# A change to a kernel

A Trainium2 kernel in Tile for eight cores. Each change is traced through the code before it is run; then its result is given, and at the end why.

## The reference

~~~python
import numpy as np
import jax
import jax.numpy as jnp
def _softmax(x, axis=-1):
    return jax.nn.softmax(x, axis=axis)
def _gelu(x):
    return jax.nn.gelu(x, approximate=True)
def _silu(x):
    return jax.nn.silu(x)
def _sigmoid(x):
    return jax.nn.sigmoid(x)
def _layernorm(x, axis=-1, eps=1e-05):
    m = jnp.mean(x, axis=axis, keepdims=True)
    v = jnp.var(x, axis=axis, keepdims=True)
    return (x - m) / jnp.sqrt(v + eps)
def _scatter_add(tgt, idx, src, axis=0):
    return tgt.at[idx].add(src)
def _segment_sum(src, seg, n):
    return jax.ops.segment_sum(src, seg, n)
kernel_name = 'mk_adj_resnorm_d2_adj_r2_8fed75'
def setup_float32(seed: int=0):
    np.random.seed(seed)
    _w = jnp.asarray
    def _rec_inputs():
        import jax
        import jax.numpy as jnp
        _gk = jax.random.key(0)
        x = -0.0005207 + 1.001 * jax.random.normal(jax.random.fold_in(_gk, 1), (8192, 128), jnp.float32)
        _a = jax.random.bernoulli(jax.random.fold_in(_gk, 2), 0.000976562, (8192, 8192))
        _a = jnp.logical_or(_a, jnp.eye(8192, dtype=bool))
        _af = _a.astype(jnp.float32)
        _af = _af * jax.random.uniform(jax.random.fold_in(_gk, 3), (8192, 8192), jnp.float32, 0.05, 1)
        adj = _af
        return (x, adj)
    x, adj = _rec_inputs()
    def _L0_gnn_setup():
        import jax, jax.numpy as jnp
        import numpy as np
        IN_DIM = 128
        OUT_DIM = 128
        N = 8192
        key = jax.random.key(0)
        k_x, k_adj, k_w, k_b = jax.random.split(key, 4)
        x = jax.random.normal(k_x, (N, IN_DIM), dtype=jnp.float32)
        adj = jax.random.uniform(k_adj, (N, N), dtype=jnp.float32)
        bound = 1.0 / np.sqrt(2 * IN_DIM)
        W = jax.random.uniform(k_w, (OUT_DIM, 2 * IN_DIM), dtype=jnp.float32, minval=-bound, maxval=bound)
        b = jax.random.uniform(k_b, (OUT_DIM,), dtype=jnp.float32, minval=-bound, maxval=bound)
        return {'x': x, 'adj': adj, 'W': W, 'b': b}
    _L0_gnn_all = _L0_gnn_setup()
    _L0_gnn_in = {k: v for k, v in _L0_gnn_all.items() if k in ('W', 'b')}
    del _L0_gnn_all
    def _L1_gnn_setup():
        import jax, jax.numpy as jnp
        import numpy as np
        ALPHA = 0.1
        N, F = (8192, 128)
        key = jax.random.key(0)
        k1, k2, k3 = jax.random.split(key, 3)
        x = jax.random.normal(k1, (N, F), dtype=jnp.float32)
        adj = jax.random.uniform(k2, (N, N), dtype=jnp.float32)
        h = jax.random.normal(k3, (N, F), dtype=jnp.float32)
        return {'x': x, 'adj': adj, 'h': h}
    _L1_gnn_all = _L1_gnn_setup()
    _L1_gnn_in = {k: v for k, v in _L1_gnn_all.items() if k in ('h',)}
    del _L1_gnn_all
    return {'x': x, 'adj': adj, 'L0_gnn_W': _L0_gnn_in['W'], 'L0_gnn_b': _L0_gnn_in['b'], 'L1_gnn_h': _L1_gnn_in['h']}
def reference_float32(x, adj, L0_gnn_W, L0_gnn_b, L1_gnn_h):
    import jax
    import jax.numpy as jnp
    def _L0_gnn_ref(x, adj, W, b):
        import jax, jax.numpy as jnp
        import numpy as np
        IN_DIM = 128
        OUT_DIM = 128
        N = 8192
        h_N = jnp.matmul(adj, x)
        h_cat = jnp.concatenate([x, h_N], axis=-1)
        out = jnp.maximum(jnp.einsum('nd,od->no', h_cat, W) + b, 0.0)
        return out
    def _L1_gnn_ref(x, adj, h):
        import jax, jax.numpy as jnp
        import numpy as np
        ALPHA = 0.1
        N, F = (8192, 128)
        return (1.0 - ALPHA) * (adj @ x) + ALPHA * h
    x = _layernorm(x + _L0_gnn_ref(x, adj, L0_gnn_W, L0_gnn_b), axis=-1)
    x = _layernorm(x + _L1_gnn_ref(x, adj, L1_gnn_h), axis=-1)
    return x
_drawn_inputs = setup_float32
def setup_float32(seed=0):
    import zlib
    import numpy as np
    out = dict(_drawn_inputs(seed))
    spreads = {}
    factors = {}
    for name, (base, spread) in spreads.items():
        noise = np.random.default_rng([zlib.crc32(name.encode()), seed]).standard_normal(out[name].shape)
        drawn = base * np.exp(spread * noise) if base else spread * noise
        out[name] = jnp.asarray(drawn.astype(out[name].dtype))
    for name, factor in factors.items():
        out[name] = (out[name] * factor).astype(out[name].dtype)
    return out
def setup_inputs():
    return {k: jnp.asarray(v).astype(jnp.bfloat16) for k, v in setup_float32(0).items()}
def reference(**inputs):
    out = reference_float32(**{k: v.astype(jnp.float32) for k, v in inputs.items()})
    return jax.tree.map(lambda v: v.astype(jnp.bfloat16), out)
~~~

## The kernel

This version passes the check below.

~~~python
from collections import deque
from contextlib import ExitStack
from concourse import bass, mybir
from concourse.masks import make_identity
FP = mybir.dt.float32
BF = mybir.dt.bfloat16
ALU = mybir.AluOpType
ACT = mybir.ActivationFunctionType
ENG = mybir.EngineType
GROUPS = [list(range(8))]
EPS = 1e-5
FINAL = ((0, 0), (0, 1), (2, 0), (2, 1))
NCH = 4
L1_PER_PIECE = 6
PREFETCH = 4
X1_LAG = 4
def input_shard_spec():
    return {
        "adj": (("core_a", "core_b", "hbm"), None),
        "L1_gnn_h": (("core_a", "core_b", "hbm"), None),
    }
def kernel(tc, ins, outs):
    nc = tc.nc
    x, adj, W, b, h = (ins[k] for k in ("x", "adj", "L0_gnn_W", "L0_gnn_b", "L1_gnn_h"))
    out = outs[0]
    pid = nc.sync.partition_id()
    with (
        tc.sbuf_pool(name="const", bufs=1) as cpool,
        tc.sbuf_pool(name="wk", bufs=2) as wk,
        tc.psum_pool(name="pacc", bufs=1) as pacc,
        tc.manual_schedule(engines={ENG.PE, ENG.DVE, ENG.Activation, ENG.SP, ENG.Pool}),
    ):
        idb = cpool.tile([128, 128], BF, name="idb")
        make_identity(nc, idb[:])
        ones = cpool.tile([1, 128], BF, name="ones")
        nc.gpsimd.memset(ones[:], 1.0)
        epst = cpool.tile([128, 1], FP, name="epst")
        nc.gpsimd.memset(epst[:], EPS)
        warm = cpool.tile([128, 1], FP, name="warm")
        nc.scalar.activation(warm[:], epst[:], ACT.Sqrt, bias=epst[:])
        wsb = cpool.tile([128, 256], BF, name="wsb")
        bsb = cpool.tile([1, 128], BF, name="bsb")
        xown = cpool.tile([128, 8, 128], BF, name="xown")
        hsb = cpool.tile([128, 8, 128], BF, name="hsb")
        wT = cpool.tile([128, 2, 128], BF, name="wT")
        xT = cpool.tile([128, 8, 128], BF, name="xT")
        adjT = [cpool.tile([128, 32, 256], FP, name=f"adjT{c}") for c in range(NCH)]
        x1all = [cpool.tile([128, 8, 2, 128], BF, name=f"x1all{c}") for c in range(NCH)]
        x1t = cpool.tile([128, 8, 128], FP, name="x1t")
        adjv = adj[:, :].rearrange("(c v q) (r g m) -> g q r c v m", c=32, v=8, g=4, m=256)
        xv = x[:, :].rearrange("(r p k) d -> p r (k d)", r=8, k=8)
        def slots(t, q):
            return t[:].rearrange("p (h k) d -> p k h d", h=2)[:, q]
        def evac(ps, name, scale):
            t = wk.tile([128, 2, 32, 4], BF, name=name)
            nc.scalar.mul(t[:], ps[:].rearrange("p (v2 h c) -> p h c v2", h=2, c=32), scale)
            return t[:].rearrange("p h c v -> p h (c v)")
        def ln_stats(y, n=2):
            st = wk.tile([128, n, 6], FP, name="st")
            mv = wk.tile([128, n, 2], FP, name="mv")
            rs = wk.tile([128, n, 1], FP, name="rs")
            for k in range(n):
                nc.vector.bn_stats(st[:, k, :], y[:, k, :])
            for k in range(n):
                nc.vector.bn_aggr(mv[:, k, :], st[:, k, :])
            nc.scalar.activation(rs[:], mv[:, :, 1:2], ACT.Sqrt, bias=epst[:])
            return mv, rs
        def ln_norm(y, mv, rs, dst, n=2):
            nc.vector.reciprocal(rs[:], rs[:])
            for k in range(n):
                nc.vector.tensor_scalar(dst[:, k, :], y[:, k, :], mv[:, k, 0:1], rs[:, k, 0:1],
                                        ALU.subtract, ALU.mult)
        acc = [pacc.tile([128, 256], FP, name=f"acc{c}") for c in range(NCH)]
        def mov(c, r, k):
            return adjT[c][:, r * 4 + k // 2, :].bitcast(BF).rearrange("p (i e) -> p e i", e=2)[:, k % 2, :]
        l1q = deque()
        def l1_unit(rc, kc):
            for r in range(8):
                for hh in range(2):
                    l1q.append((rc, kc, r, hh))
        def l1_run(n):
            while n and l1q:
                rc, kc, r, hh = l1q.popleft()
                nc.tensor.matmul(acc[rc][:], lhsT=x1all[kc][:, r, hh, :], rhs=mov(rc, r, kc + 4 * hh),
                                 start=(kc == 0 and r == 0 and hh == 0),
                                 stop=(kc == NCH - 2 and r == 7 and hh == 1))
                n -= 1
        st8 = {}
        def send(cc, i, every, mine):
            dst = every[:].rearrange("p r k d -> p r (k d)")
            inc = cc.remote_dma_broadcast_einops(dst, mine[:].rearrange("p k d -> p (k d)"),
                                                 remote_sem=cc.sems[i], repeat="R p f -> S p R f")
            cc.wait_inc(cc.sems[i], inc, acquire=[dst])
        def epi_w(c, hT):
            wp = pacc.tile([128, 2, 128], FP, name="wp", tag="misc", bufs=2)
            for hh in range(2):
                nc.tensor.matmul(wp[:, hh, :], lhsT=xT[:, c + 4 * hh, :], rhs=wT[:, 0, :], start=True, stop=False)
                nc.tensor.matmul(wp[:, hh, :], lhsT=ones[:], rhs=bsb[:], start=False, stop=False)
                nc.tensor.matmul(wp[:, hh, :], lhsT=hT[:, hh, :], rhs=wT[:, 1, :], start=False, stop=True)
            st8["wp"] = wp
        def epi_a(c):
            y = wk.tile([128, 2, 128], FP, name="y")
            nc.vector.scalar_tensor_tensor(y[:], st8["wp"][:], 0.0, slots(xown, c), ALU.max, ALU.add)
            st8["ln"] = (y, *ln_stats(y))
        def epi_b(c):
            x1 = wk.tile([128, 2, 128], BF, name="x1")
            ln_norm(*st8["ln"], x1)
            send(st8["cc"], c, x1all[c], x1)
            nc.gpsimd.tensor_add(slots(x1t, c), slots(x1t, c), x1[:])
        with (
            tc.sbuf_pool(name="xp", bufs=1) as xpool,
            tc.sbuf_pool(name="nat", bufs=6) as npool,
            tc.collective(replica_groups=GROUPS, shared_outs=[t[:] for t in x1all], sems=NCH) as cc,
        ):
            st8["cc"] = cc
            nats = deque()
            def load(n):
                if n >= 8 * NCH:
                    return
                c, r = n // 8, n % 8
                if c == 0:
                    nc.sync.dma_start(out=xall[:, r].rearrange("p k d -> p (k d)"), in_=xv[:, r, :])
                nt = npool.tile([128, 8, 256], BF, name="nat")
                for g in range(4):
                    (nc.gpsimd if g == 3 else nc.sync).dma_start(out=nt[32 * g:32 * g + 32], in_=adjv[g, c, r])
                nats.append(nt)
                if n == 3:
                    nc.sync.dma_start(out=wsb[:], in_=W[:, :])
                    nc.sync.dma_start(out=bsb[:], in_=b[:].unsqueeze(0))
                    nc.sync.dma_start(
                        out=xown[:].rearrange("p k d -> p (k d)"),
                        in_=x[bass.ds(pid * 1024, 1024), :].rearrange("(p k) d -> p (k d)", k=8))
                if n == 7:
                    nc.sync.dma_start(out=hsb[:].rearrange("p k d -> p (k d)"),
                                      in_=h[:, :].rearrange("(p k) d -> p (k d)", k=8))
            xall = xpool.tile([128, 8, 8, 128], BF, name="xall")
            for n in range(PREFETCH):
                load(n)
            for c in range(NCH):
                hps = pacc.tile([128, 256], FP, name="hps", tag="hps", bufs=2)
                for r in range(8):
                    load(c * 8 + r + PREFETCH)
                    nt = nats.popleft()
                    nc.vector.transpose(
                        adjT[c][:, r * 4:r * 4 + 4, :].rearrange("p s (v t) -> p v s t", t=32),
                        nt[:].bitcast(FP).rearrange("p v (t s) -> p v s t", s=4))
                    for k in range(8):
                        nc.tensor.matmul(hps[:], lhsT=xall[:, r, k, :], rhs=mov(c, r, k),
                                         start=(r == 0 and k == 0), stop=(r == 7 and k == 7))
                    if c == 0 and r == 4:
                        pw = pacc.tile([128, 4, 128], BF, name="pw", tag="misc", bufs=2)
                        for k in range(2):
                            nc.tensor.transpose(pw[:, k, :], wsb[:, k * 128:(k + 1) * 128], idb[:])
                        nc.scalar.copy(wT[:], pw[:, 0:2, :])
                        for gg in range(2):
                            px = pacc.tile([128, 4, 128], BF, name="px", tag="misc", bufs=2)
                            for k in range(4):
                                nc.tensor.transpose(px[:, k, :], xown[:, gg * 4 + k, :], idb[:])
                            nc.scalar.copy(xT[:, gg * 4:(gg + 1) * 4, :], px[:])
                    if c == 0 and r == 7:
                        nc.gpsimd.tensor_scalar(x1t[:], hsb[:], 0.1, None, ALU.mult)
                    if c > 0:
                        if r == 0:
                            epi_a(c - 1)
                            for kc in range(c - 1):
                                l1_unit(c - 1, kc)
                        if r == 1:
                            epi_b(c - 1)
                        if r == X1_LAG:
                            for rc in range(c):
                                l1_unit(rc, c - 1)
                        l1_run(L1_PER_PIECE)
                    if r == 7:
                        st8["hps"] = hps
                        hT = evac(hps, "hT", 1.0)
                        l1_run(4)
                        epi_w(c, hT)
            epi_a(NCH - 1)
            epi_b(NCH - 1)
            for kc in range(NCH - 1):
                l1_unit(NCH - 1, kc)
            l1_run(10000)
        with ExitStack() as ostack, tc.sbuf_pool(name="og", bufs=1) as opool:
            ov = out[:, :].rearrange("(r p k) d -> p r (k d)", r=8, k=8)
            kc = NCH - 1
            ogs = [opool.tile([128, 8, 2, 128], BF, name=f"og{gi}") for gi in range(len(FINAL))]
            cc = ostack.enter_context(tc.collective(replica_groups=GROUPS, shared_outs=[t[:] for t in ogs], sems=len(FINAL)))
            for gi, (q, hf) in enumerate(FINAL):
                oT = wk.tile([128, 2, 32, 4], BF, name="oT")
                for j in range(2):
                    rc = q + j
                    a = acc[rc][:].rearrange("p (v2 h c) -> p h v2 c", h=2, c=32)[:, hf]
                    for r in range(8):
                        for hh in range(2):
                            k = kc + 4 * hh
                            mv = adjT[rc][:, r * 4 + k // 2, :].bitcast(BF).rearrange(
                                "p (v2 h c e) -> p e h v2 c", h=2, c=32, e=2)[:, k % 2, hf]
                            nc.tensor.matmul(a, lhsT=x1all[kc][:, r, hh, :], rhs=mv,
                                             start=False, stop=True, skip_group_check=True)
                    nc.scalar.mul(oT[:, j], a.rearrange("p v c -> p c v"), 0.9)
                op = pacc.tile([128, 2, 128], BF, name="op", tag="misc", bufs=2)
                for j in range(2):
                    nc.tensor.transpose(op[:, j, :], oT[:, j].rearrange("p c v -> p (c v)"), idb[:])
                y = wk.tile([128, 2, 128], FP, name="y")
                k0 = q + 4 * hf
                nc.vector.tensor_add(y[:], op[:], x1t[:, k0:k0 + 2, :])
                mv, rs = ln_stats(y)
                o = wk.tile([128, 2, 128], BF, name="o")
                ln_norm(y, mv, rs, o)
                og = ogs[gi]
                send(cc, gi, og, o)
                nc.sync.dma_start(out=ov[:, :, k0 * 128:(k0 + 2) * 128], in_=og[:].rearrange("p r k d -> p r (k d)"))
~~~

## The check

Each version is built for the chip and then run in the instruction-level simulator with its race detector on. The run must end, and the outputs must be finite and agree with the reference within bounds. A version can fail by a data race, a semaphore race, a deadlock, NaN or inf, wrong values, a read of memory that it has not written, or a refusal by the build. The simulator fills memory that was never written with NaN and refuses most reads of bytes that still belong to an earlier tile. Tile gives a tile its slot at its first write; tiles of one tag take their slots in the order in which the code first writes them, while other ready work may be reordered; a deadlock over slots is found when the kernel is built. The race detector takes semaphore waits and drains, with what follows from them, as order. Queue order serves between TensorE's matmuls and transposes, except in the row-tile case below; on another engine it does not order a compute instruction's write after an earlier compute instruction's read, whatever the distance. It also counts as data races, when nothing orders them, two engines on one PSUM bank and 32-partition quadrant, reads included; two matmuls from different row tiles of one tiling mode into one bank and quadrant; and two Pool instructions in which different Q7 cores both read or both write the same 16 partitions, the cores being counted from each operand's start partition. A wait on an engine's compute instruction covers its earlier compute instructions. Most reads of SBUF or PSUM bytes last written under another tensor's name are refused, padding included.

## Change 1, to the kernel above

~~~diff
--- before.py
+++ after.py
@@ -9,21 +9,25 @@
 ENG = mybir.EngineType
 GROUPS = [list(range(8))]
 EPS = 1e-5
-FINAL = ((0, 0), (0, 1), (2, 0), (2, 1))
-NCH = 4
-L1_PER_PIECE = 6
+NQ = 8
+GR = ((0, 1), (2, 3), (4, 5), (6,), (7,))
+GOF = {q: (g, i) for g, qs in enumerate(GR) for i, q in enumerate(qs)}
+L1_PER_PIECE = 8
 PREFETCH = 4
-X1_LAG = 4
+X1_LAG = 5
+FILL = 12
 def input_shard_spec():
     return {
-        "adj": (("core_a", "core_b", "hbm"), None),
-        "L1_gnn_h": (("core_a", "core_b", "hbm"), None),
+        "adj": (("core_a", "core_b"), None),
+        "L1_gnn_h": (("core_a", "core_b"), None),
     }
 def kernel(tc, ins, outs):
     nc = tc.nc
     x, adj, W, b, h = (ins[k] for k in ("x", "adj", "L0_gnn_W", "L0_gnn_b", "L1_gnn_h"))
     out = outs[0]
     pid = nc.sync.partition_id()
+    blk = pid // 2
+    half = pid % 2
     with (
         tc.sbuf_pool(name="const", bufs=1) as cpool,
         tc.sbuf_pool(name="wk", bufs=2) as wk,
@@ -44,46 +48,46 @@
         hsb = cpool.tile([128, 8, 128], BF, name="hsb")
         wT = cpool.tile([128, 2, 128], BF, name="wT")
         xT = cpool.tile([128, 8, 128], BF, name="xT")
-        adjT = [cpool.tile([128, 32, 256], FP, name=f"adjT{c}") for c in range(NCH)]
-        x1all = [cpool.tile([128, 8, 2, 128], BF, name=f"x1all{c}") for c in range(NCH)]
+        adjT = [cpool.tile([128, 32, 128], FP, name=f"adjT{q}") for q in range(NQ)]
+        x1all = [cpool.tile([128, 8, len(qs), 128], BF, name=f"x1all{g}") for g, qs in enumerate(GR)]
         x1t = cpool.tile([128, 8, 128], FP, name="x1t")
-        adjv = adj[:, :].rearrange("(c v q) (r g m) -> g q r c v m", c=32, v=8, g=4, m=256)
-        xv = x[:, :].rearrange("(r p k) d -> p r (k d)", r=8, k=8)
-        def slots(t, q):
-            return t[:].rearrange("p (h k) d -> p k h d", h=2)[:, q]
-        def evac(ps, name, scale):
-            t = wk.tile([128, 2, 32, 4], BF, name=name)
-            nc.scalar.mul(t[:], ps[:].rearrange("p (v2 h c) -> p h c v2", h=2, c=32), scale)
-            return t[:].rearrange("p h c v -> p h (c v)")
-        def ln_stats(y, n=2):
-            st = wk.tile([128, n, 6], FP, name="st")
-            mv = wk.tile([128, n, 2], FP, name="mv")
-            rs = wk.tile([128, n, 1], FP, name="rs")
+        adjv = adj[:, :].rearrange("(p b k) (a g m) -> b k a g p m", p=128, b=2, a=4, g=4)
+        xv = x[:, :].rearrange("(a p k) d -> a p k d", a=4, k=16)
+        hv = h[:, :].rearrange("(p b k) d -> b p k d", b=2, k=8)
+        def ln_stats(y, n):
+            st = wk.tile([128, n, 6], FP, name=f"st{n}")
+            mv = wk.tile([128, n, 2], FP, name=f"mv{n}")
+            rs = wk.tile([128, n, 1], FP, name=f"rs{n}")
             for k in range(n):
                 nc.vector.bn_stats(st[:, k, :], y[:, k, :])
             for k in range(n):
                 nc.vector.bn_aggr(mv[:, k, :], st[:, k, :])
             nc.scalar.activation(rs[:], mv[:, :, 1:2], ACT.Sqrt, bias=epst[:])
             return mv, rs
-        def ln_norm(y, mv, rs, dst, n=2):
+        def ln_norm(y, mv, rs, dst, n):
             nc.vector.reciprocal(rs[:], rs[:])
             for k in range(n):
                 nc.vector.tensor_scalar(dst[:, k, :], y[:, k, :], mv[:, k, 0:1], rs[:, k, 0:1],
                                         ALU.subtract, ALU.mult)
-        acc = [pacc.tile([128, 256], FP, name=f"acc{c}") for c in range(NCH)]
-        def mov(c, r, k):
-            return adjT[c][:, r * 4 + k // 2, :].bitcast(BF).rearrange("p (i e) -> p e i", e=2)[:, k % 2, :]
+        acc = [pacc.tile([128, 4, 128], FP, name=f"acc{i}") for i in range(2)]
+        def blockT(q, a, kk):
+            return adjT[q][:, a * 8 + kk // 2, :].bitcast(BF).rearrange("p (i e) -> p e i", e=2)[:, kk % 2, :]
         l1q = deque()
-        def l1_unit(rc, kc):
-            for r in range(8):
-                for hh in range(2):
-                    l1q.append((rc, kc, r, hh))
+        todo = [(rc, kc) for rc in range(NQ) for kc in range(NQ)]
+        started, loaded, known = set(), set(), set()
+        def l1_more():
+            for u in list(todo):
+                if u[0] in loaded and u[1] in known:
+                    todo.remove(u)
+                    l1q.extend((*u, r) for r in range(8))
         def l1_run(n):
             while n and l1q:
-                rc, kc, r, hh = l1q.popleft()
-                nc.tensor.matmul(acc[rc][:], lhsT=x1all[kc][:, r, hh, :], rhs=mov(rc, r, kc + 4 * hh),
-                                 start=(kc == 0 and r == 0 and hh == 0),
-                                 stop=(kc == NCH - 2 and r == 7 and hh == 1))
+                rc, kc, r = l1q.popleft()
+                g, i = GOF[kc]
+                nc.tensor.matmul(acc[rc // 4][:, rc % 4, :], lhsT=blockT(rc, r // 2, 8 * (r % 2) + kc),
+                                 rhs=x1all[g][:, r, i, :], start=rc // 4 not in started,
+                                 stop=(kc == NQ - 1 and r == 7), skip_group_check=True)
+                started.add(rc // 4)
                 n -= 1
         st8 = {}
         def send(cc, i, every, mine):
@@ -91,122 +95,129 @@
             inc = cc.remote_dma_broadcast_einops(dst, mine[:].rearrange("p k d -> p (k d)"),
                                                  remote_sem=cc.sems[i], repeat="R p f -> S p R f")
             cc.wait_inc(cc.sems[i], inc, acquire=[dst])
-        def epi_w(c, hT):
-            wp = pacc.tile([128, 2, 128], FP, name="wp", tag="misc", bufs=2)
-            for hh in range(2):
-                nc.tensor.matmul(wp[:, hh, :], lhsT=xT[:, c + 4 * hh, :], rhs=wT[:, 0, :], start=True, stop=False)
-                nc.tensor.matmul(wp[:, hh, :], lhsT=ones[:], rhs=bsb[:], start=False, stop=False)
-                nc.tensor.matmul(wp[:, hh, :], lhsT=hT[:, hh, :], rhs=wT[:, 1, :], start=False, stop=True)
-            st8["wp"] = wp
-        def epi_a(c):
-            y = wk.tile([128, 2, 128], FP, name="y")
-            nc.vector.scalar_tensor_tensor(y[:], st8["wp"][:], 0.0, slots(xown, c), ALU.max, ALU.add)
-            st8["ln"] = (y, *ln_stats(y))
-        def epi_b(c):
-            x1 = wk.tile([128, 2, 128], BF, name="x1")
-            ln_norm(*st8["ln"], x1)
-            send(st8["cc"], c, x1all[c], x1)
-            nc.gpsimd.tensor_add(slots(x1t, c), slots(x1t, c), x1[:])
+        def epi_w(q, hT):
+            g, i = GOF[q]
+            if i == 0:
+                st8["wp"] = pacc.tile([128, 2, 128], FP, name="wp", tag="misc", bufs=2)
+            wp = st8["wp"]
+            nc.tensor.matmul(wp[:, i, :], lhsT=xT[:, q, :], rhs=wT[:, 0, :], start=True, stop=False)
+            nc.tensor.matmul(wp[:, i, :], lhsT=ones[:], rhs=bsb[:], start=False, stop=False)
+            nc.tensor.matmul(wp[:, i, :], lhsT=hT[:], rhs=wT[:, 1, :], start=False, stop=True)
+        def epi_a(g):
+            qs = GR[g]
+            n = len(qs)
+            y = wk.tile([128, n, 128], FP, name=f"y{n}")
+            nc.vector.scalar_tensor_tensor(y[:], st8["wp"][:, 0:n, :], 0.0, xown[:, qs[0]:qs[0] + n, :], ALU.max, ALU.add)
+            st8["ln"] = (y, *ln_stats(y, n))
+        def epi_b(g):
+            qs = GR[g]
+            n = len(qs)
+            x1 = wk.tile([128, n, 128], BF, name=f"x1{n}")
+            ln_norm(*st8["ln"], x1, n)
+            send(st8["cc"], g, x1all[g], x1)
+            sl = x1t[:, qs[0]:qs[0] + n, :]
+            nc.gpsimd.tensor_add(sl, sl, x1[:])
         with (
             tc.sbuf_pool(name="xp", bufs=1) as xpool,
             tc.sbuf_pool(name="nat", bufs=6) as npool,
-            tc.collective(replica_groups=GROUPS, shared_outs=[t[:] for t in x1all], sems=NCH) as cc,
+            tc.collective(replica_groups=GROUPS, shared_outs=[t[:] for t in x1all], sems=len(GR)) as cc,
         ):
             st8["cc"] = cc
             nats = deque()
             def load(n):
-                if n >= 8 * NCH:
+                if n >= 4 * NQ:
                     return
-                c, r = n // 8, n % 8
-                if c == 0:
-                    nc.sync.dma_start(out=xall[:, r].rearrange("p k d -> p (k d)"), in_=xv[:, r, :])
-                nt = npool.tile([128, 8, 256], BF, name="nat")
-                for g in range(4):
-                    (nc.gpsimd if g == 3 else nc.sync).dma_start(out=nt[32 * g:32 * g + 32], in_=adjv[g, c, r])
+                q, a = n // 4, n % 4
+                if q == 0:
+                    nc.sync.dma_start(out=xall[:, a].rearrange("p k d -> p (k d)"),
+                                      in_=xv[a].rearrange("p k d -> p (k d)"))
+                nt = npool.tile([128, 4, 512], BF, name="nat")
+                for g in range(2):
+                    nc.sync.dma_start(
+                        out=nt[64 * g:64 * g + 64],
+                        in_=adjv[bass.ds(half, 1), q, a, 2 * g:2 * g + 2].rearrange("b g (c v) m -> (b g) c v m", v=4))
                 nats.append(nt)
-                if n == 3:
+                if n == 2:
                     nc.sync.dma_start(out=wsb[:], in_=W[:, :])
                     nc.sync.dma_start(out=bsb[:], in_=b[:].unsqueeze(0))
                     nc.sync.dma_start(
                         out=xown[:].rearrange("p k d -> p (k d)"),
-                        in_=x[bass.ds(pid * 1024, 1024), :].rearrange("(p k) d -> p (k d)", k=8))
-                if n == 7:
+                        in_=x[bass.ds(blk * 2048, 2048), :].rearrange("(p b k) d -> b p (k d)", b=2, k=8)[bass.ds(half, 1)]
+                        .rearrange("b p f -> p (b f)"))
+                if n == 5:
                     nc.sync.dma_start(out=hsb[:].rearrange("p k d -> p (k d)"),
-                                      in_=h[:, :].rearrange("(p k) d -> p (k d)", k=8))
-            xall = xpool.tile([128, 8, 8, 128], BF, name="xall")
+                                      in_=hv[bass.ds(half, 1)].rearrange("b p k d -> p (b k d)"))
+            xall = xpool.tile([128, 4, 16, 128], BF, name="xall")
             for n in range(PREFETCH):
                 load(n)
-            for c in range(NCH):
-                hps = pacc.tile([128, 256], FP, name="hps", tag="hps", bufs=2)
-                for r in range(8):
-                    load(c * 8 + r + PREFETCH)
-                    nt = nats.popleft()
-                    nc.vector.transpose(
-                        adjT[c][:, r * 4:r * 4 + 4, :].rearrange("p s (v t) -> p v s t", t=32),
-                        nt[:].bitcast(FP).rearrange("p v (t s) -> p v s t", s=4))
-                    for k in range(8):
-                        nc.tensor.matmul(hps[:], lhsT=xall[:, r, k, :], rhs=mov(c, r, k),
-                                         start=(r == 0 and k == 0), stop=(r == 7 and k == 7))
-                    if c == 0 and r == 4:
-                        pw = pacc.tile([128, 4, 128], BF, name="pw", tag="misc", bufs=2)
-                        for k in range(2):
-                            nc.tensor.transpose(pw[:, k, :], wsb[:, k * 128:(k + 1) * 128], idb[:])
-                        nc.scalar.copy(wT[:], pw[:, 0:2, :])
-                        for gg in range(2):
-                            px = pacc.tile([128, 4, 128], BF, name="px", tag="misc", bufs=2)
-                            for k in range(4):
-                                nc.tensor.transpose(px[:, k, :], xown[:, gg * 4 + k, :], idb[:])
-                            nc.scalar.copy(xT[:, gg * 4:(gg + 1) * 4, :], px[:])
-                    if c == 0 and r == 7:
-                        nc.gpsimd.tensor_scalar(x1t[:], hsb[:], 0.1, None, ALU.mult)
-                    if c > 0:
-                        if r == 0:
-                            epi_a(c - 1)
-                            for kc in range(c - 1):
-                                l1_unit(c - 1, kc)
-                        if r == 1:
-                            epi_b(c - 1)
-                        if r == X1_LAG:
-                            for rc in range(c):
-                                l1_unit(rc, c - 1)
-                        l1_run(L1_PER_PIECE)
-                    if r == 7:
-                        st8["hps"] = hps
-                        hT = evac(hps, "hT", 1.0)
-                        l1_run(4)
-                        epi_w(c, hT)
-            epi_a(NCH - 1)
-            epi_b(NCH - 1)
-            for kc in range(NCH - 1):
-                l1_unit(NCH - 1, kc)
-            l1_run(10000)
+            ready = {}
+            for n in range(4 * NQ):
+                q, a = n // 4, n % 4
+                if a == 0:
+                    hps = pacc.tile([128, 128], FP, name="hps", tag="hps", bufs=2)
+                load(n + PREFETCH)
+                nt = nats.popleft()
+                nc.vector.transpose(
+                    adjT[q][:, a * 8:a * 8 + 8, :].rearrange("p s (t v) -> p v s t", v=4),
+                    nt[:].bitcast(FP).rearrange("p v (t s) -> p v s t", s=8))
+                for kk in range(16):
+                    nc.tensor.matmul(hps[:], lhsT=xall[:, a, kk, :], rhs=blockT(q, a, kk),
+                                     start=(a == 0 and kk == 0), stop=(a == 3 and kk == 15))
+                if n == 2:
+                    pw = pacc.tile([128, 4, 128], BF, name="pw", tag="misc", bufs=2)
+                    for k in range(2):
+                        nc.tensor.transpose(pw[:, k, :], wsb[:, k * 128:(k + 1) * 128], idb[:])
+                    nc.scalar.copy(wT[:], pw[:, 0:2, :])
+                    for gg in range(2):
+                        px = pacc.tile([128, 4, 128], BF, name="px", tag="misc", bufs=2)
+                        for k in range(4):
+                            nc.tensor.transpose(px[:, k, :], xown[:, gg * 4 + k, :], idb[:])
+                        nc.scalar.copy(xT[:, gg * 4:(gg + 1) * 4, :], px[:])
+                if n == 6:
+                    nc.gpsimd.tensor_scalar(x1t[:], hsb[:], 0.1, None, ALU.mult)
+                for act in ready.pop(n, ()):
+                    act()
+                l1_more()
+                l1_run(L1_PER_PIECE)
+                if a == 3:
+                    loaded.add(q)
+                    hT = wk.tile([128, 128], BF, name="hT")
+                    nc.scalar.copy(hT[:], hps[:])
+                    l1_run(4)
+                    epi_w(q, hT)
+                    g, i = GOF[q]
+                    if i == len(GR[g]) - 1:
+                        ready.setdefault(n + 1, []).append(lambda g=g: epi_a(g))
+                        ready.setdefault(n + 2, []).append(lambda g=g: epi_b(g))
+                        ready.setdefault(n + X1_LAG, []).append(lambda g=g: known.update(GR[g]))
+            for n in sorted(ready):
+                for act in ready[n]:
+                    if n <= 4 * NQ + 1:
+                        act()
+            known.update(range(NQ - 1))
+            loaded.update(range(NQ))
+            l1_more()
+            l1_run(8 * FILL)
+            known.add(NQ - 1)
+            l1_more()
+            rest = sorted(l1q, key=lambda u: GOF[u[0]][0])
+            l1q.clear()
         with ExitStack() as ostack, tc.sbuf_pool(name="og", bufs=1) as opool:
-            ov = out[:, :].rearrange("(r p k) d -> p r (k d)", r=8, k=8)
-            kc = NCH - 1
-            ogs = [opool.tile([128, 8, 2, 128], BF, name=f"og{gi}") for gi in range(len(FINAL))]
-            cc = ostack.enter_context(tc.collective(replica_groups=GROUPS, shared_outs=[t[:] for t in ogs], sems=len(FINAL)))
-            for gi, (q, hf) in enumerate(FINAL):
-                oT = wk.tile([128, 2, 32, 4], BF, name="oT")
-                for j in range(2):
-                    rc = q + j
-                    a = acc[rc][:].rearrange("p (v2 h c) -> p h v2 c", h=2, c=32)[:, hf]
-                    for r in range(8):
-                        for hh in range(2):
-                            k = kc + 4 * hh
-                            mv = adjT[rc][:, r * 4 + k // 2, :].bitcast(BF).rearrange(
-                                "p (v2 h c e) -> p e h v2 c", h=2, c=32, e=2)[:, k % 2, hf]
-                            nc.tensor.matmul(a, lhsT=x1all[kc][:, r, hh, :], rhs=mv,
-                                             start=False, stop=True, skip_group_check=True)
-                    nc.scalar.mul(oT[:, j], a.rearrange("p v c -> p c v"), 0.9)
-                op = pacc.tile([128, 2, 128], BF, name="op", tag="misc", bufs=2)
-                for j in range(2):
-                    nc.tensor.transpose(op[:, j, :], oT[:, j].rearrange("p c v -> p (c v)"), idb[:])
-                y = wk.tile([128, 2, 128], FP, name="y")
-                k0 = q + 4 * hf
-                nc.vector.tensor_add(y[:], op[:], x1t[:, k0:k0 + 2, :])
-                mv, rs = ln_stats(y)
-                o = wk.tile([128, 2, 128], BF, name="o")
-                ln_norm(y, mv, rs, o)
-                og = ogs[gi]
-                send(cc, gi, og, o)
-                nc.sync.dma_start(out=ov[:, :, k0 * 128:(k0 + 2) * 128], in_=og[:].rearrange("p r k d -> p r (k d)"))
+            ov = out[:, :].rearrange("(a p b k) d -> b p a (k d)", a=4, b=2, k=8)
+            ogs = [opool.tile([128, 8, len(qs), 128], BF, name=f"og{g}") for g, qs in enumerate(GR)]
+            cc = ostack.enter_context(tc.collective(replica_groups=GROUPS, shared_outs=[t[:] for t in ogs], sems=len(GR)))
+            for g, qs in enumerate(GR):
+                n, k0 = len(qs), qs[0]
+                l1q.extend(u for u in rest if u[0] in qs)
+                l1_run(10000)
+                y = wk.tile([128, n, 128], FP, name=f"y{n}")
+                nc.vector.scalar_tensor_tensor(y[:], acc[k0 // 4][:, k0 % 4:k0 % 4 + n, :], 0.9, x1t[:, k0:k0 + n, :],
+                                               ALU.mult, ALU.add)
+                mv, rs = ln_stats(y, n)
+                o = wk.tile([128, n, 128], BF, name=f"o{n}")
+                ln_norm(y, mv, rs, o, n)
+                og = ogs[g]
+                send(cc, g, og, o)
+                for bb in range(2):
+                    nc.sync.dma_start(out=ov[bb, :, :, k0 * 128:(k0 + n) * 128],
+                                      in_=og[:].rearrange("p (a b) k d -> b p a (k d)", b=2)[bb])
~~~

### Trace

1. Hunks in order.
   - Constants: eight quarters `NQ`, groups `GR` of sizes 2,2,2,1,1, the map `GOF`, and `X1_LAG` 5. Adj and h are now sharded four ways, and `blk` and `half` come from `pid`.
   - Tiles: `adjT` is eight [128,32,128] FP tiles and `x1all` is five tiles by group. The views `adjv`, `xv` and `hv` are new. The `wk` tags are split by n.
   - L1: `acc` is two full-bank tiles with four column slots each. Operands are swapped (`blockT` stationary, x1 moving), and `start` fires once per bank.
   - Epilogues: `epi_w/a/b` go by group, with `wp` filled over two quarters.
   - Loads: two 64-partition DMAs per nat tile, all on sync. The transpose has a new layout. The `ready` schedule and `rest` are new.
   - Final: DVE reads `acc` directly. There are five sends and two output DMAs per group.

2. Which rows does a core own? The old spec used three axes with x rows at `pid * 1024`, so pid counts hbm fastest. Four-way shards then belong to `pid // 2`, and each has 2048 rows. Row p*16 + b*8 + k with b = `half` is used in `adjv` ("(p b k)"), `hv` and `xown`. For pid 5: blk 2, half 1, xown row 4096 + 16p + 8 + k. All three views agree.

3. Nat load, n=0, g=0. The source `adjv[ds(half,1), q, a, 0:2]` is [1,2,128,512], then "(b g) c v m" gives [2,32,4,512]. The destination `nt[0:64]` is [64,4,512]. Both hold 131072 elements in the order g, c, v, m, so partition 64g+32gi+c receives row c*4+v. The ranks differ (4 against 3). Is that refused? The DMA page lets the two sides have different dims: k is taken from each pattern's own slowest dim, 2 and 64 here. The destination itself keeps one partition dim, so the rule about later dims stepping partitions is not broken by the printed pattern. Whether the builder insists on equal shapes, or on few balanced dims, is not in the printed lines. That stays a residual build risk.

4. Transpose. Input FP is [128,4,256] as "p v (t s) -> p v s t", s=8, giving [128,4,8,32]. The output `adjT[q][:, a*8:a*8+8]` as "p s (t v) -> p v s t" gives the same shape. Block result: partition 32G+t, slot a*8+s, free index c*4+v = p. The bf16 column inside a is G*512 + t*16 + 2s + e = 16*(32G+t) + kk with kk = 2s+e. `blockT` picks slot kk//2 and half kk%2. `xall[p, a, kk]` is row a*2048+16p+kk. They match; for a=3, kk=15, P=127 both give 8191.

5. Layer 0: hps[d, p] gets 64 matmuls over a and kk, start at (0,0), stop at (3,15). `hT` copies it to [128,128] bf16. `epi_w` gives [p, o] with xT[:, q], whose column p is xown[p, q]. The order of `wT` is unchanged. The `wp` second group's `start=True` clears bits of the bank after group 0 ended, and its data remains, as the Trainium skill's "PSUM — Partial Sum Buffer" page says.

6. Could `st8["wp"]` be replaced before `epi_a` reads it? Group 0 ends at n=7, is read at n=8, and the next wp comes at n=11. Group 2 ends at 23, is read at 24, next at 27. Group 3 ends at 27, is read at 28, next at 31. Group 4 ends at 31, and its epi_a at 32 and epi_b at 33 run in the tail loop (`n <= 33`). The key 36 is skipped, but `known.add(NQ - 1)` replaces it. Key 32 also holds group 3's known update, harmless. Misc slots: pw, px, px, wp0, wp1 rotate over two, each older reader already written in program order. No slot cycle.

7. L1 indices. x1all[g][p, r, i] is rank r's row (r//2)*2048+16p+8(r%2)+kc. `blockT(rc, r // 2, 8*(r % 2)+kc)` is the same column. For r=7, kc=7: slot 24+7=31, e=1, in range. The output [row p, d] lands in `acc[rc // 4][:, rc % 4]`, 128 fp32 columns.

8. Can one `start` serve four groups in a bank? The first matmul of bank 0 is rc=0, and it clears all bits of the bank. rc=1's first finds its bits clear and overwrites, later ones add. Bank 1 starts at its first rc=4..7 unit via `started`. This is the skill's idiom of `first_mm` only on the first matmul issued there, with disjoint columns. The open groups are covered by `skip_group_check=True`.

9. Are units lost or repeated? `todo` has 64 pairs, each removed once into eight entries. After `loaded.update(range(NQ))` and `known` full, all are queued. `rest` is partitioned by `u[0] in qs` over five groups covering 0..7. Each pair is issued once, 512 matmuls. A unit enters only after its x1 send (n+2 before n+5; in the tail, sends precede), so no read before the acquired bytes is coded. rc is in `loaded` only after its four transposes.

10. Does any rank wait in a circle? Every rank runs the same order; the send of group g depends on epilogues from matmuls placed ahead of its consumers, so likely nothing circular arises.

11. PSUM sharing in the final part: DVE reads acc[0] columns 0:2 while PE goes on with columns 2:4 of the same bank. This is a collision if unordered. Both are accesses of one tile, and Tile serialises same-bank pairs of two engines within a tensor, even at disjoint columns. PE waits for the read. Only one DVE input is in PSUM, since `x1t` is SBUF; `epi_a` likewise.

12. Space. PSUM: acc 2, hps 2, misc 2, six banks. SBUF bytes: adjT 131072, x1all 16384, x1t 4096, xown+hsb+xT 6144, wsb+wT 1024, idb+ones+bsb 768, two small 64: 159552. xall 16384, nat 24576. wk: (y 1536, x1 768, hT 256, o 768, small 224) × 2 = 7104. The total is 207616 against about 208 KiB, so it fits. The og tiles come after xp and nat have closed.

13. Pool and h: `x1t` is written whole at n=6 from `hsb`, whose load is issued at load(5), n=1. The first add is at n=9. The pool add is in place on its own partitions. Prefetch 4 with six nat buffers reuses the slot of n-2, whose transpose is already earlier in the program.

14. Output: `ov[bb]` row a*2048+16p+8b+k, and og's r = 2a+b. Both sides are [128,4,n*128]. The value is 0.9·acc + 0.1h + x1, as the reference asks, with one bf16 rounding fewer than before.

15. Weighing. Indices, bits, slots, schedule and space all close. The riskiest new access is the nat DMA with unlike ranks on its two sides; its element order is closed by "b g (c v) m -> (b g) c v m" against `nt[64 * g:64 * g + 64]`, but acceptance by the build is not shown. Second is DVE on a bank that PE is filling, closed by Tile's bank tracking. The forecast is a pass, with a build refusal as the main alternative.

Verdict before the run: it passes the check (chance of passing: 75 in 100).

### Result

The version passed the check.

## Why change 1 passed

A near version gave wrong values:

~~~text
AssertionError: relative error 2.987452e-01 > 2e-2
assert 0.29874515582853195 < 0.02
~~~

From that version to this one:

~~~diff
--- before.py
+++ after.py
@@ -86,7 +86,7 @@
                 g, i = GOF[kc]
                 nc.tensor.matmul(acc[rc // 4][:, rc % 4, :], lhsT=blockT(rc, r // 2, 8 * (r % 2) + kc),
-                                 rhs=x1all[g][:, r, i, :], start=rc not in started,
+                                 rhs=x1all[g][:, r, i, :], start=rc // 4 not in started,
                                  stop=(kc == NQ - 1 and r == 7), skip_group_check=True)
-                started.add(rc)
+                started.add(rc // 4)
                 n -= 1
         st8 = {}
@@ -133,8 +133,8 @@
                                       in_=xv[a].rearrange("p k d -> p (k d)"))
                 nt = npool.tile([128, 4, 512], BF, name="nat")
-                for g in range(4):
+                for g in range(2):
                     nc.sync.dma_start(
-                        out=nt[32 * g:32 * g + 32],
-                        in_=adjv[bass.ds(half, 1), q, a, g].rearrange("b (c v) m -> c (b v) m", v=4))
+                        out=nt[64 * g:64 * g + 64],
+                        in_=adjv[bass.ds(half, 1), q, a, 2 * g:2 * g + 2].rearrange("b g (c v) m -> (b g) c v m", v=4))
                 nats.append(nt)
                 if n == 2:
~~~

The weakest place is accumulation in `acc`. Each of its two tiles is one PSUM bank, and four row quarters have open sums there at once.

The deciding rule is in the Trainium skill's page "PSUM — Partial Sum Buffer". A matmul with `first_mm` clears the written bits of its whole bank in the quadrants it writes, and leaves the data. The next matmul without the flag overwrites wherever the bit is clear. `start=rc // 4 not in started` with `started.add(rc // 4)` sets the flag once per bank. The first matmuls of the other three quarters find clear bits in their own columns and overwrite, and later ones add.

The near version had `start=rc not in started`. At n = 12, quarters 0, 1 and 2 are loaded and kc 0 and 1 are known. The units run in the order (0,0), (0,1), (1,0) and so on. The start of (1,0) clears quarter 0's bits, so unit (0,2), queued at n = 20, overwrites the sum over kc 0 and 1. Finite sums with terms missing fit the relative error of 2.987452e-01, although the message names no instruction. `skip_group_check=True` stands in both versions.

Both forms of the nat load put row c*4+v on the same partition, so they move the same data. The chip was not run.

The trace in hindsight. The forecast was right. Step 8 decided it: one start per bank, disjoint columns, and a first write onto clear bits. Step 9 supports it by showing that each unit is queued once. Recounted and confirmed are the 512 matmuls, the 207616 bytes, slot 31 and row 8191.

Step 3 left open whether the build accepts a four-dimensional source against a three-dimensional destination; the pass settles that it does. Step 2 took the order of the sharding axes from the old `pid * 1024`, an inference that the pass supports. Step 11 relied on Tile's tracking of accesses to one bank, and the run reported no conflict.

To carry over. When a change packs several interleaved accumulation groups into the same quadrants of one PSUM bank, check that `start` is keyed by the bank rather than by the group, and that the first matmul issued there carries it while the groups use disjoint columns.
